# Double-buffered selection matrices in the GNN segment-sum pipeline, with three layer buffers relocated to make room

A Trainium2 kernel in raw Bass, reviewed for correctness before it was run.

## The reference

~~~python
import numpy as np
import jax
import jax.numpy as jnp
def _softmax(x, axis=-1):
    return jax.nn.softmax(x, axis=axis)
def _gelu(x):
    return jax.nn.gelu(x, approximate=True)
def _silu(x):
    return jax.nn.silu(x)
def _sigmoid(x):
    return jax.nn.sigmoid(x)
def _layernorm(x, axis=-1, eps=1e-05):
    m = jnp.mean(x, axis=axis, keepdims=True)
    v = jnp.var(x, axis=axis, keepdims=True)
    return (x - m) / jnp.sqrt(v + eps)
def _scatter_add(tgt, idx, src, axis=0):
    return tgt.at[idx].add(src)
def _segment_sum(src, seg, n):
    return jax.ops.segment_sum(src, seg, n)
kernel_name = 'mk_gnn_ffn_d1_gnn_r8_4796fd'
def setup_inputs(seed: int=0):
    np.random.seed(seed)
    _w = jnp.asarray
    def _rec_inputs():
        import jax
        import jax.numpy as jnp
        _gk = jax.random.key(seed)
        x = -8.776e-05 + 1 * jax.random.normal(jax.random.fold_in(_gk, 1), (6250, 512), jnp.float32)
        src = jax.random.randint(jax.random.fold_in(_gk, 2), (100000,), 0, 6250, jnp.int32)
        dst = jax.random.randint(jax.random.fold_in(_gk, 3), (100000,), 0, 6250, jnp.int32)
        _o = jnp.argsort(dst, stable=True)
        src = src[_o]
        dst = dst[_o]
        return (x, src, dst)
    x, src, dst = _rec_inputs()
    def _L0_gnn_setup():
        import jax, jax.numpy as jnp
        import numpy as np
        N, E, D = (1250, 20000, 512)
        def _sage_layer(h, src, dst, W_self, W_neigh, b, n_nodes):
            agg = jax.ops.segment_sum(h[src], dst, num_segments=n_nodes)
            deg = jax.ops.segment_sum(jnp.ones_like(dst, dtype=h.dtype), dst, num_segments=n_nodes)
            h_neigh = agg / jnp.maximum(deg, 1.0)[:, None]
            return jax.nn.relu(h @ W_self + h_neigh @ W_neigh + b)
        key = jax.random.key(seed)
        ks = jax.random.split(key, 8)
        scale = 1.0 / np.sqrt(D)
        return {'feats': jax.random.normal(ks[0], (N, D), dtype=jnp.float32), 'src': jax.random.randint(ks[1], (E,), 0, N, dtype=jnp.int32), 'dst': jax.random.randint(ks[2], (E,), 0, N, dtype=jnp.int32), 'W_self1': jax.random.normal(ks[3], (D, D), dtype=jnp.float32) * scale, 'W_neigh1': jax.random.normal(ks[4], (D, D), dtype=jnp.float32) * scale, 'b1': jnp.zeros((D,), dtype=jnp.float32), 'W_self2': jax.random.normal(ks[5], (D, D), dtype=jnp.float32) * scale, 'W_neigh2': jax.random.normal(ks[6], (D, D), dtype=jnp.float32) * scale, 'b2': jnp.zeros((D,), dtype=jnp.float32)}
    _L0_gnn_all = _L0_gnn_setup()
    _L0_gnn_in = {k: v for k, v in _L0_gnn_all.items() if k in ('W_self1', 'W_neigh1', 'b1', 'W_self2', 'W_neigh2', 'b2')}
    del _L0_gnn_all
    def _L0_ffn_setup():
        import jax, jax.numpy as jnp
        import numpy as np
        EPS = 1e-05
        TOP_K = 2
        def _moe_forward(x, Wg, W1, b1, W2, b2, gamma, beta):
            B, S, D = x.shape
            xf = x.reshape(-1, D)
            logits = xf @ Wg
            topv, topi = jax.lax.top_k(logits, TOP_K)
            gate_w = jax.nn.softmax(topv, axis=-1)
            h = jax.nn.relu(jnp.einsum('td,edh->teh', xf, W1) + b1[None])
            y = jnp.einsum('teh,ehd->ted', h, W2) + b2[None]
            mu = jnp.mean(y, axis=-1, keepdims=True)
            var = jnp.mean((y - mu) ** 2, axis=-1, keepdims=True)
            y = (y - mu) / jnp.sqrt(var + EPS) * gamma[None] + beta[None]
            y_sel = jnp.take_along_axis(y, topi[:, :, None], axis=1)
            out = jnp.sum(gate_w[:, :, None] * y_sel, axis=1)
            return out.reshape(B, S, D)
        key = jax.random.key(seed)
        ks = jax.random.split(key, 8)
        B, S, D, H, E = (4, 256, 512, 512, 8)
        sd = lambda fan_in: 1.0 / np.sqrt(fan_in)
        x = jax.random.normal(ks[0], (B, S, D), dtype=jnp.float32)
        Wg = jax.random.uniform(ks[1], (D, E), jnp.float32, -sd(D), sd(D))
        W1 = jax.random.uniform(ks[2], (E, D, H), jnp.float32, -sd(D), sd(D))
        b1 = jax.random.uniform(ks[3], (E, H), jnp.float32, -sd(D), sd(D))
        W2 = jax.random.uniform(ks[4], (E, H, D), jnp.float32, -sd(H), sd(H))
        b2 = jax.random.uniform(ks[5], (E, D), jnp.float32, -sd(H), sd(H))
        gamma = jnp.ones((E, D), jnp.float32)
        beta = jnp.zeros((E, D), jnp.float32)
        return {'x': x, 'Wg': Wg, 'W1': W1, 'b1': b1, 'W2': W2, 'b2': b2, 'gamma': gamma, 'beta': beta}
    _L0_ffn_all = _L0_ffn_setup()
    _L0_ffn_in = {k: v for k, v in _L0_ffn_all.items() if k in ('Wg', 'W1', 'b1', 'W2', 'b2', 'gamma', 'beta')}
    del _L0_ffn_all
    return {'x': x, 'src': src, 'dst': dst, 'L0_gnn_W_self1': _L0_gnn_in['W_self1'], 'L0_gnn_W_neigh1': _L0_gnn_in['W_neigh1'], 'L0_gnn_b1': _L0_gnn_in['b1'], 'L0_gnn_W_self2': _L0_gnn_in['W_self2'], 'L0_gnn_W_neigh2': _L0_gnn_in['W_neigh2'], 'L0_gnn_b2': _L0_gnn_in['b2'], 'L0_ffn_Wg': _L0_ffn_in['Wg'], 'L0_ffn_W1': _L0_ffn_in['W1'], 'L0_ffn_b1': _L0_ffn_in['b1'], 'L0_ffn_W2': _L0_ffn_in['W2'], 'L0_ffn_b2': _L0_ffn_in['b2'], 'L0_ffn_gamma': _L0_ffn_in['gamma'], 'L0_ffn_beta': _L0_ffn_in['beta']}
def reference(x, src, dst, L0_gnn_W_self1, L0_gnn_W_neigh1, L0_gnn_b1, L0_gnn_W_self2, L0_gnn_W_neigh2, L0_gnn_b2, L0_ffn_Wg, L0_ffn_W1, L0_ffn_b1, L0_ffn_W2, L0_ffn_b2, L0_ffn_gamma, L0_ffn_beta):
    import jax
    import jax.numpy as jnp
    def _L0_gnn_ref(feats, src, dst, W_self1, W_neigh1, b1, W_self2, W_neigh2, b2):
        import jax, jax.numpy as jnp
        import numpy as np
        N, E, D = (1250, 20000, 512)
        def _sage_layer(h, src, dst, W_self, W_neigh, b, n_nodes):
            agg = jax.ops.segment_sum(h[src], dst, num_segments=n_nodes)
            deg = jax.ops.segment_sum(jnp.ones_like(dst, dtype=h.dtype), dst, num_segments=n_nodes)
            h_neigh = agg / jnp.maximum(deg, 1.0)[:, None]
            return jax.nn.relu(h @ W_self + h_neigh @ W_neigh + b)
        n_nodes = feats.shape[0]
        h = _sage_layer(feats, src, dst, W_self1, W_neigh1, b1, n_nodes)
        h = _sage_layer(h, src, dst, W_self2, W_neigh2, b2, n_nodes)
        return h
    def _L0_ffn_ref(x, Wg, W1, b1, W2, b2, gamma, beta):
        import jax, jax.numpy as jnp
        import numpy as np
        EPS = 1e-05
        TOP_K = 2
        def _moe_forward(x, Wg, W1, b1, W2, b2, gamma, beta):
            B, S, D = x.shape
            xf = x.reshape(-1, D)
            logits = xf @ Wg
            topv, topi = jax.lax.top_k(logits, TOP_K)
            gate_w = jax.nn.softmax(topv, axis=-1)
            h = jax.nn.relu(jnp.einsum('td,edh->teh', xf, W1) + b1[None])
            y = jnp.einsum('teh,ehd->ted', h, W2) + b2[None]
            mu = jnp.mean(y, axis=-1, keepdims=True)
            var = jnp.mean((y - mu) ** 2, axis=-1, keepdims=True)
            y = (y - mu) / jnp.sqrt(var + EPS) * gamma[None] + beta[None]
            y_sel = jnp.take_along_axis(y, topi[:, :, None], axis=1)
            out = jnp.sum(gate_w[:, :, None] * y_sel, axis=1)
            return out.reshape(B, S, D)
        return _moe_forward(x, Wg, W1, b1, W2, b2, gamma, beta)
    x = x + _L0_gnn_ref(_layernorm(x, axis=-1), src, dst, L0_gnn_W_self1, L0_gnn_W_neigh1, L0_gnn_b1, L0_gnn_W_self2, L0_gnn_W_neigh2, L0_gnn_b2)
    x = x + _L0_ffn_ref(_layernorm(x, axis=-1)[None], L0_ffn_Wg, L0_ffn_W1, L0_ffn_b1, L0_ffn_W2, L0_ffn_b2, L0_ffn_gamma, L0_ffn_beta)[0]
    return x
_drawn_inputs = setup_inputs
def setup_inputs(seed=0):
    import zlib
    import numpy as np
    out = dict(_drawn_inputs(seed))
    spreads = {'L0_gnn_b1': (0.0, 0.1),
     'L0_gnn_b2': (0.0, 0.1),
     'L0_ffn_gamma': (1.0, 0.2),
     'L0_ffn_beta': (0.0, 0.1)}
    factors = {}
    for name, (base, spread) in spreads.items():
        noise = np.random.default_rng([zlib.crc32(name.encode()), seed]).standard_normal(out[name].shape)
        drawn = base * np.exp(spread * noise) if base else spread * noise
        out[name] = jnp.asarray(drawn.astype(out[name].dtype))
    for name, factor in factors.items():
        out[name] = (out[name] * factor).astype(out[name].dtype)
    return out
~~~

## The kernel before

This version passed the check below.

Parts that the change does not touch are left out, as marked.

~~~python
from contextlib import ExitStack
import numpy as np
import concourse.bass as bass
from concourse import mybir
F32 = mybir.dt.float32
F32R = mybir.dt.float32r
F16 = mybir.dt.float16
BF16 = mybir.dt.bfloat16
I32 = mybir.dt.int32
U32 = mybir.dt.uint32
ALU = mybir.AluOpType
ACT = mybir.ActivationFunctionType
AX = mybir.AxisListType
P = 128
N, D, E = 6250, 512, 100000
NE = 8
KC = D // P
NT = -(-N // P)
LAST = N - P
EPS = 1e-5
PACK = 1024
ST = 17
EB, EP = 7, 112
ET = EB * EP
ETP = ET + ST
FAR = 1.0e6
TT = -(-E // P)
SLOTS = 28
FLY = 14
BATCH = 4
assert SLOTS % FLY == 0 and SLOTS % BATCH == 0
LAG = ST + BATCH - 1
assert LAG % BATCH == 0 and SLOTS > LAG + BATCH
SELW = 3
NSEL = -(-ST // SELW)
SEG0 = 1
HEAD = (4, 5)
UP = 2.0 ** 11
EXPONENT = 0x7F800000
LN_ROWS = 4
LN_CH = -(-N // (P * LN_ROWS))
LN_BUF = 4
LN_IN = 5
LN_LEFT = N - (LN_CH - 1) * P * LN_ROWS
assert 0 < LN_LEFT <= P
EVEN = 96
TE = NT + 1
REGION = TE * P
COLS = NE * TE
DUP = NT * P - N
MID = N // 2
AHEAD = 2
LEAST = 2
YT = 2 * NT + LEAST * NE + 1
TQ = YT + 1
LQ = AHEAD + YT + TE
NB = NE * KC
def start_of(g):
    return min(g * P, LAST)
def build(nc, x, src, dst, w_self1, w_neigh1, b1, w_self2, w_neigh2, b2, Wg, W1, eb1, W2, eb2, gamma, beta, out):
    xn_d = nc.dram_tensor("xn_scratch", (N, 2 * D), F16, kind="Internal").ap()
    h1_d = nc.dram_tensor("h1_scratch", (N, 2 * D), F16, kind="Internal").ap()
    xn2_d = nc.dram_tensor("xn2_scratch", (N, D), F32, kind="Internal").ap()
    gate_d = nc.dram_tensor("gate_scratch", (N, NE), F32, kind="Internal").ap()
    wsplit_d = nc.dram_tensor("expert_weights_scratch", (NB, P, 2, 2, D), F32, kind="Internal").ap()
    with ExitStack() as ctx:
        def sem(name):
            return ctx.enter_context(nc.semaphore(name))
        def sbc(c, name, shape, dt=F32):
            return c.enter_context(nc.sbuf_tensor(name, shape, dt))
# ... lines 71 to 118 left out
        store_all = sb("store_all", [P, 32, D])
        rows, w_raw = store_all[:, 0:SLOTS].bitcast(F16), store_all[:, 24:32].rearrange("p (m k) n -> p m k n", m=2)
        raw_blocks = store_all[:, SLOTS:SLOTS + 2]
        bias_all = sb("bias", [2, 2, D], F32R)
# ... lines 123 to 126 left out
        run = sb("run", [P, NE])
        with ExitStack() as c1:
            ln_in = [store_all[:, i * LN_ROWS:(i + 1) * LN_ROWS] for i in range(LN_IN)]
            ln_out = [store_all[:, LN_IN * LN_ROWS:(LN_IN + 1) * LN_ROWS].bitcast(F16) if i < 1 else
                      sbc(c1, f"ln_out{i}", [P, LN_ROWS, 2 * D], F16)[:] for i in range(LN_BUF)]
            ln_bst = [sbc(c1, f"ln_bst{i}", [P, LN_ROWS, 6]) for i in range(2)]
            ln_mv = [sbc(c1, f"ln_mv{i}", [P, LN_ROWS, 2]) for i in range(2)]
# ... lines 134 to 159 left out
            bias_t = ln_out[1][0:2, 0:2, :].bitcast(F32)
            w_max = sbc(c1, "w_max", [P, 1])
            w_min = sbc(c1, "w_min", [P, 1])
            w_abs = sbc(c1, "w_abs", [P, 1])
            b_max = sbc(c1, "b_max", [2, 1])
            b_min = sbc(c1, "b_min", [2, 1])
            b_abs = sbc(c1, "b_abs", [2, 1])
            f_wide = sbc(c1, "f_wide", [NT, EP])
            n_wide = sbc(c1, "n_wide", [NT, EP])
            base = sbc(c1, "base", [EP, NT])
            ahead = sbc(c1, "ahead", [EP, NT, EB])
            in_win = sbc(c1, "in_win", [EP, NT, EB])
            in_more = cmp_m
            need = sbc(c1, "need", [EP, EB])
            rank_i = sbc(c1, "rank_i", [P, NE, TE], I32)
            col_i = sbc(c1, "col_i", [P, COLS], I32)
            part_i = sbc(c1, "part_i", [P, 1], I32)
            part = sbc(c1, "part", [P, 1])
            ecol_i = sbc(c1, "ecol_i", [P, NE, NE], I32)
            erow_i = sbc(c1, "erow_i", [P, NE, NE], I32)
            ecol = sbc(c1, "ecol", [P, NE, NE])
            erow = sbc(c1, "erow", [P, NE, NE])
        with ExitStack() as c2:
            of_experts = sbc(c2, "of_experts", [P, 6 * 1024])
            sel = sbc(c2, "sel", [P, ST + 1, P], F16)
            iota_g = sbc(c2, "iota_g", [P, 2, P])
            pair = sbc(c2, "pair", [P, 2 * D], F16)
            agg_s = sbc(c2, "agg_s", [P, D])
            self_t = sbc(c2, "self_t", [P, 2 * D], F16)
            aT = sbc(c2, "aT", [P, 2, KC, P], F32R)
            sT = sbc(c2, "sT", [P, 2, KC, P], F32R)
            x2_t = sbc(c2, "x2_t", [P, D])
            h_t = x2_t
            x_t, xn2_t = w_raw[:, 1, 0], w_raw[:, 1, 1]
            w_both = sbc(c2, "w_both", [P, 2, 2, D], F32R)
            w_hi, w_lo = w_both[:, 0], w_both[:, 1]
            oh_r1 = sbc(c2, "oh_r1", [P, P], F32R)
            oh_flat = w_both[:].rearrange("p h m n -> p (h m n)")
            out_oh = oh_flat[:, 0:NE * P].rearrange("p (e r) -> p e r", e=NE)
            oh_c = [oh_flat[:, NE * P + j * COLS:NE * P + (j + 1) * COLS] for j in range(2)]
            oh_r = [oh_flat[:, NE * P + 2 * COLS:NE * P + 2 * COLS + P], oh_r1[:]]
            xT = w_raw[:, 1, 2].rearrange("p (k n) -> p k n", k=KC)
            deg_m = sbc(c2, "deg_m", [P, 1])
            bst = sbc(c2, "bst", [P, 6])
            mv = sbc(c2, "mv", [P, 2])
            std = sbc(c2, "std", [P, 1])
            rstd = sbc(c2, "rstd", [P, 1])
            nmr = sbc(c2, "nmr", [P, 1])
            lg = sbc(c2, "lg", [P, NE])
            mx8 = sbc(c2, "mx8", [P, NE])
            ix8 = sbc(c2, "ix8", [P, NE], U32)
            e01 = sbc(c2, "e01", [P, 2])
            mask = sbc(c2, "mask", [P, 2, NE])
# ... lines 213 to 226 left out
            ebase = sbc(c2, "ebase", [P, NE])
        with ExitStack() as c3:
            m_x2, m_y2 = store_all[:, 13:15], store_all[:, 15:17]
            m_h, m_yb, m_n, m_ng = (store_all[:, i] for i in range(4))
# ... lines 231 to 260 left out
        ps = ctx.enter_context(nc.psum_tensor("ps", [P, 8, 512], F32))
        aT_p, xT_p = (ps[:, i, :] for i in (2, 5))
        dense_p = [ps[:, i, :] for i in (4, 3)]
        agg_p = [ps[:, i, :] for i in range(2)]
        deg_p = [ps[:, 6 + i, 0:2] for i in range(2)]
        sT_p = xT_p
        bound_p = ps[:, 3, 2 * P:3 * P]
# ... lines 268 to 304 left out
        s_rdeg2 = sem("s_rdeg2")
        names = ("iota sel selx arr slot seg segx node rdeg0 rdeg evac aggT aggHi aggLo self selfT selfHi "
                 "selfLo selfUsed dense relu res store xt bst mv std rstd nmr xn2 xT xTc logit lg mx ix e01 mask both pref "
                 "run prod place oh listed xst").split()
        L = [{n: sem(f"s{l + 1}_{n}") for n in names if (n not in ("rdeg0", "rdeg", "relu") if l else n not in
# ... lines 310 to 313 left out
        M = {n: sem(f"m_{n}") for n in ("xT xHi xLo h hc hT hr hHi hLo y yb bst mv std r rg b norm gam out "
# ... lines 315 to 317 left out
        CONST, CONSTV = 24, 26
        SPARE = 6
        PLACE = 5
        TAB_DONE = 36
        BOUNDED = 5
        SCALED = BOUNDED + 8
        NEED_DONE = 34
        EXPERT = 16 * (2 * KC + 3)
        GATED = 8
        STORED = 16 * (NT + 1)
        CNT_DONE = 13
        ENDS = CNT_DONE - 3
        LISTED = 2 * NE + 2
        block = ctx.enter_context(nc.Block())
        def value(eng, cell, top):
            return eng.value_load(cell, min_val=0, max_val=top)
        def all_tiles(eng):
            return eng.value_load(tab_tiles[0:1, NE:NE + 1], min_val=2 * NT, max_val=YT - 2)
        def last_but_one(eng):
            return eng.value_load(tab_end[0:1, 0:1], min_val=2 * NT - 2, max_val=YT - 4)
        def weights_hi(act, n, par):
            act.wait_ge(s_raw, n * 32 + 32)
# ... lines 340 to 348 left out
        def ln_rows(c):
            return range(LN_ROWS if c < LN_CH - 1 else 1)
        def all_xn(eng):
            for i in range(LN_BUF):
                eng.wait_ge(s_xn[i], 16 * (len(range(i, LN_CH, LN_BUF)) + (i == (LN_CH - 1) % LN_BUF)))
        def biases(dve):
            dve.wait_ge(s_brow, 32)
            dve.wait_ge(s_xn[1], 16 * len(range(1, LN_CH, LN_BUF)))
            dve.tensor_copy(bias_all[:], bias_raw[:]).then_inc(s_bstep, 1)
            dve.wait_ge(s_bstep, 1)
            dve.tensor_scalar(bias_t[:], bias_all[:].bitcast(F32), rsel[:, 1:2], None, ALU.mult).then_inc(s_bstep, 1)
            dve.tensor_scalar(bias_raw[:], bias_raw[:], rsel[:, 0:1], None, ALU.mult).then_inc(s_bstep, 1)
            dve.wait_ge(s_bstep, 3)
            dve.tensor_tensor(bias_all[:], bias_t[:], bias_raw[:], ALU.add).then_inc(s_bstep, 1)
            dve.wait_ge(s_bstep, 4)
        def weights_ready(dve, n):
            dve.wait_ge(s_wlo, n * 2 + 2)
            dve.sem_inc(s_wset, 1)
        def alone(eng, semaphore, v):
            eng.wait_ge(semaphore, v)
            eng.sem_inc(s_passed, 1)
        def within(v, top):
            return v if isinstance(v, int) else v.with_bounds(min_val=0, max_val=top)
        def layer(eng, l, hooks, step=None, ahead=0, opening=None, tail=None, loop_end=None, early=None, drain=None):
            head = HEAD[l]
            def cell(t, i):
                return t[0:1, i:i + 1] if isinstance(i, int) else t[0:1, bass.ds(i, 1)]
            def tiles_of(g):
                packed = value(eng, cell(tab_tile, g), ET * PACK + ET)
                return within(packed // PACK, ET), within(packed % PACK, ET)
            def tile(g, p, more={}):
                steps = step and not (isinstance(g, int) and g + ahead >= NT)
                if steps:
                    t0, n = tiles_of(g + ahead)
                if opening:
                    opening(g, p)
                for k in range(ST + 1):
                    for f, d in hooks.get(k, []):
                        if not isinstance(g, int) or g >= max(d, 0):
                            f(g - d, (p - d) % 2)
                    for f in more.get(k, []):
                        f(g - head, p)
                    if k < ST and steps:
                        step(k, g + ahead, (p + ahead) % 2, None, t0 + k)
                if step:
                    if ahead:
                        t0, n = tiles_of(g)
                    with eng.If_lt(eng.to_reg(0), eng.to_reg(n)):
                        x0 = value(eng, cell(tab_extra, g), NT * ET)
                        with eng.Fori(0, n) as j:
                            step(ST, g, p, x0 + j, within(t0 + ST + j, ETP - 1))
                        if loop_end:
                            loop_end(x0 + n)
                if tail:
                    tail(g, p)
            def pairs(g0, g1, more={}):
                with eng.Fori(0, (g1 - g0) // 2) as i:
                    for h in range(2):
                        tile(i * 2 + (g0 + h), (g0 + h) % 2, more)
            if ahead:
                t0, n = tiles_of(0)
                for k in range(ST):
                    step(k, 0, 0, None, t0 + k)
            for g in range(head):
                tile(g, g % 2)
            if early:
                pairs(head, head + NB, early)
            loop0 = head + (NB if early else 0)
            loop1 = loop0 + (NT - 2 - loop0) // 2 * 2
            pairs(loop0, loop1)
            for g in range(loop1, NT):
                tile(g, g % 2)
            if drain:
                drain(NT - 1)
                return
            for g in range(NT, NT + max(d for fs in hooks.values() for _, d in fs)):
                for k in sorted(hooks):
                    for f, d in hooks[k]:
                        if g - d < NT:
                            f(g - d, (g - d) % 2)
        def of_half(t, q):
            return t[:, q % 2] if isinstance(q, int) else \
                t[:, bass.ds(q % 2, 1), :].rearrange("p a d -> p (a d)")
        def slot_of(t):
            return rows[:, bass.ds(t % SLOTS, 1), :].rearrange("p a d -> p (a d)")
        def own_rows(n):
            return (slice(DUP, DUP + EVEN), slice(DUP + EVEN, P)) if isinstance(n, int) and n == NT - 1 else \
                (slice(0, P),)
        def rows_at(t, n):
            return t[start_of(n):start_of(n) + P, :] if isinstance(n, int) else t[bass.ds(n * P, P), :]
        @block.sync
        def _(sp):
            def chunk_of(t, c):
                r0 = c * P * LN_ROWS
                return t[r0:r0 + P * LN_ROWS, :].rearrange("(p j) d -> p j d", p=P) if c < LN_CH - 1 else \
                    t[r0:N, :].rearrange("(p j) d -> p j d", j=1)
            def parts(c):
                return (slice(0, P),) if c < LN_CH - 1 else (slice(0, EVEN), slice(EVEN, LN_LEFT))
            def load_chunk(c):
                for r in parts(c):
                    sp.dma_start(ln_part(ln_in[c % LN_IN], c)[r], chunk_of(x, c)[r]).then_inc(s_ln_in[c % LN_IN], 16)
            def store_chunk(c):
                sp.wait_ge(s_ln_out, c + 1)
                for r in parts(c):
                    sp.dma_start(chunk_of(xn_d, c)[r], ln_part(ln_out[c % LN_BUF], c)[r]).then_inc(s_xn[c % LN_BUF], 16)
            def load_set(n, wa, wb):
                if not (isinstance(n, int) and n == 0):
                    sp.wait_ge(s_wset, n)
                sp.dma_start(w_raw[:, 0], wa.rearrange("(k p) n -> p k n", p=P)).then_inc(s_raw, 16)
# ... lines 458 to 463 left out
            for c in range(LN_CH):
# ... lines 465 to 467 left out
                if c == 2:
                    load_set(0, w_neigh1, w_self1)
                    for i, b in enumerate((b1, b2)):
                        sp.dma_start(bias_raw[:, i], brow(b).to_broadcast([2, D])).then_inc(s_brow, 16)
            load_set(1, w_neigh2, w_self2)
            def load_expert(e, par, landed=None):
                for k in range(KC):
                    for h in range(2):
                        sp.dma_start(wts_e[:, par, k, h].bitcast(F32), wsplit_d[e * KC + k, :, h] if isinstance(e, int) else
                                     wsplit_d[bass.ds(e * KC + k, 1), :, h].rearrange("a p m n -> (a p) m n")) \
                            .then_inc(s_expert[par], 16)
                        if landed is not None:
                            alone(sp, s_expert[par], landed + 16 * (2 * k + h + 1))
            def load_rows_of(e, par):
                at = (lambda t: t[e:e + 1]) if isinstance(e, int) else (lambda t: t[bass.ds(e, 1)])
                for i, d in enumerate((eb2, gamma, beta)):
                    sp.dma_start(gbb[:, par, i], at(d).to_broadcast([P, D])).then_inc(s_expert[par], 16)
            def arrived(l, b, j):
                sp.wait_ge(s_rows[j % FLY], (b * (SLOTS // FLY) + j // FLY + 1) * 16 + l * 16 * len(range(j % FLY, TT, FLY)))
                sp.sem_inc(L[l]["arr"], 1)
            def freed(l, b, j):
                S = L[l]
                m = b * (SLOTS // BATCH) + (j - LAG) // BATCH
                packed = value(sp, tab_need[0:1, m:m + 1] if isinstance(m, int) else
                               tab_need[0:1, bass.ds(within(m, ET // BATCH - 1), 1)], NT * (ST + 1) * PACK)
                sp.wait_ge(S["seg"], packed // PACK + SEG0)
                sp.wait_ge(S["segx"], packed % PACK + 1)
                sp.sem_inc(S["slot"], BATCH)
            def forward(l, b, j):
                arrived(l, b, j)
                if j % BATCH == 0 and (not isinstance(b, int) or b * SLOTS + j >= LAG):
                    freed(l, b, j)
            for l in range(2):
# ... lines 501 to 506 left out
                for j in range(SLOTS):
                    forward(l, 0, j)
                with sp.Fori(1, TT // SLOTS) as b:
                    for j in range(SLOTS):
                        forward(l, b, j)
# ... lines 512 to 540 left out
        def _(pool):
            k = [0]
            def did(ins, wait=False):
                k[0] += 1
                ins.then_inc(s_const, 1)
# ... lines 546 to 576 left out
            for l, rows_d in ((0, xn_d), (1, h1_d)):
                S = L[l]
# ... lines 579 to 618 left out
            def scatter(q, half):
# ... lines 620 to 623 left out
                pool.indirect_dma_start(out, bass.IndirectOffsetOnAxis(ap=idx_s[:, half:half + 1], axis=0), m_y2[:, half], None,
                                        compute_op=ALU.add).then_inc(M["scat"], 16)
            def tile_m(q, half, pair):
                gather_x(q + 3, 1 - half)
                gather_gates(q, half)
# ... lines 629 to 673 left out
        def _(act):
# ... lines 675 to 711 left out
            for l in range(2):
                S = L[l]
# ... lines 714 to 885 left out
        def _(dve):
            kv = [0]
            def didv(ins, wait=False):
                kv[0] += 1
                ins.then_inc(s_constv, 1)
# ... lines 891 to 987 left out
            def tables():
                dve.wait_ge(s_edges, 128)
                t(dve.tensor_copy(ed_f[:, 0], ed_i[:, 0]), wait=False)
                t(dve.tensor_copy(ed_f[:, 1], ed_i[:, 1]))
                t(dve.tensor_reduce(out=t_max[:], in_=ed_f[:, 1], axis=AX.X, op=ALU.max), wait=False)
                t(dve.tensor_reduce(out=t_min[:], in_=ed_f[:, 1], axis=AX.X, op=ALU.min))
                over_g = lambda a: a.unsqueeze(1).to_broadcast([EP, NT, EB])
# ... lines 995 to 1003 left out
            def tables2():
                dve.wait_ge(s_tabT, 1)
                t(dve.tensor_reduce(out=first_g[:], in_=ps[0:NT, 4, 0:EP], axis=AX.X, op=ALU.min), wait=False)
                t(dve.tensor_reduce(out=end_g[:], in_=ps[0:NT, 4, P:P + EP], axis=AX.X, op=ALU.max))
                t(dve.tensor_tensor(span_g[:], end_g[:], first_g[:], ALU.subtract))
                t(dve.tensor_scalar(n_g2[:], span_g[:], -float(ST), 0.0, ALU.add, ALU.max))
                t(dve.tensor_scalar(f_wide[:], onesq[0:NT, 0:EP], first_g[:, 0:1], None, ALU.mult), wait=False)
                t(dve.tensor_scalar(n_wide[:], onesq[0:NT, 0:EP], n_g2[:, 0:1], None, ALU.mult))
                dve.wait_ge(s_tabT, 2)
                for j in range(2):
                    dstl = srcT if j == 0 else dstT
                    t(dve.tensor_copy(dstl[:, 0:4 * EP], ps[:, 2 * j, 0:4 * EP]), wait=False)
                    t(dve.tensor_copy(dstl[:, 4 * EP:ET], ps[:, 2 * j + 1, 0:3 * EP]), wait=False)
                dve.wait_ge(s_tabT, 3)
                t(dve.tensor_copy(tab_extra[:], ps[0:1, 5, 0:NT + 1]), wait=False)
                t(dve.tensor_copy(f_row[:], ps[0:1, 5, P:P + NT]), wait=False)
                t(dve.tensor_copy(n_row[:, 0:NT], ps[0:1, 5, 2 * P:2 * P + NT]))
                t(dve.scalar_tensor_tensor(out=tab_tile[:], in0=f_row[:], scalar=float(PACK), in1=n_row[:, 0:NT],
                                           op0=ALU.mult, op1=ALU.add), wait=False)
                over_b = lambda a: a.unsqueeze(2).to_broadcast([EP, NT, EB])
                tiles = tid[:].unsqueeze(1).to_broadcast([EP, NT, EB])
                b_first, b_extra, b_more = (ps[0:EP, 6, i * P:i * P + NT] for i in range(3))
                t(dve.tensor_tensor(ahead[:], tiles, over_b(b_first), ALU.subtract), wait=False)
                t(dve.scalar_tensor_tensor(out=base[:], in0=iota[0:EP, 0:NT], scalar=float(ST * PACK), in1=b_extra,
                                           op0=ALU.mult, op1=ALU.add))
                t(dve.tensor_scalar(in_win[:], ahead[:], 1.0, float(ST), ALU.add, ALU.min), wait=False)
                t(dve.tensor_scalar(in_more[:], ahead[:], float(1 - ST), 0.0, ALU.add, ALU.max))
                t(dve.tensor_tensor(in_more[:], in_more[:], over_b(b_more), ALU.min))
                t(dve.scalar_tensor_tensor(out=in_win[:], in0=in_win[:], scalar=float(PACK), in1=in_more[:],
                                           op0=ALU.mult, op1=ALU.add))
                t(dve.tensor_tensor(in_win[:], in_win[:], over_b(base[:]), ALU.add))
                t(dve.scalar_tensor_tensor(out=in_win[:], in0=ahead[:], scalar=0.0, in1=in_win[:],
                                           op0=ALU.is_ge, op1=ALU.mult))
                t(dve.tensor_reduce(out=need[:], in_=in_win[:].rearrange("p g b -> p b g"), axis=AX.X, op=ALU.max))
            def tables3():
                dve.wait_ge(s_tabT, 4)
                part1 = 4 * EP // BATCH
                t(dve.tensor_copy(tab_need[:, 0:part1],
                                  ps[0:1, 7, 0:4 * EP].rearrange("a (m b) -> a m b", b=BATCH)[:, :, BATCH - 1]), wait=False)
                t(dve.tensor_copy(tab_need[:, part1:], ps[0:1, 4, 0:3 * EP]
                                  .rearrange("a (m b) -> a m b", b=BATCH)[:, :, BATCH - 1]))
# ... lines 1045 to 1071 left out
            for l in range(2):
                S = L[l]
# ... lines 1074 to 1079 left out
                    dve.wait_ge(L[0]["store"], STORED)
                    dve.wait_ge(s_wst, 32 * NB + 1)
                    dve.wait_ge(s_const, CONST + 2)
                    dve.tensor_copy(ebase[:], ebase_i[:]).then_inc(s_constv, 1)
                    dve.tensor_copy(tq[:], tq_i[:]).then_inc(s_constv, 1)
                    dve.wait_ge(s_constv, CONSTV + 1)
                    dve.wait_ge(L[0]["rdeg"], NT)
                    dve.tensor_scalar(rdeg2[:], rdeg[:], re2[:, 0:1], None, ALU.mult).then_inc(s_rdeg2, 1)
                    dve.tensor_copy(run[:], ebase[:]).then_inc(s_constv, 1)
                    dve.wait_ge(s_constv, CONSTV + 3)
                def tile_iota(g, p):
                    dve.tensor_scalar(iota_g[:, p, :], iota[:], start_col[:, g:g + 1] if isinstance(g, int) else
                                      start_col[:, bass.ds(g, 1)], None, ALU.add).then_inc(S["iota"], 1)
                def next_iota(g, p):
                    dve.wait_ge(S["sel"], g * NSEL)
                    tile_iota(g + 1, 1 - p)
                def selections(k, g, p, x, t):
                    if k % SELW and k < ST:
                        return
                    if k == 0:
                        dve.wait_ge(S["iota"], g + 1)
                    w = min(SELW, ST - k) if k < ST else 1
                    if k == ST:
                        dve.wait_ge(S["segx"], x + 1)
                    elif not (isinstance(g, int) and g == 0):
                        dve.wait_ge(S["seg"], (g - 1) * ST + (k + w + SEG0))
                    dve.tensor_tensor(
                        sel[:, k:k + w, :], iota_g[:, p, :].unsqueeze(1).to_broadcast([P, w, P]),
                        dstT[:, bass.ds(t, w)].unsqueeze(2).to_broadcast([P, w, P]), ALU.is_equal) \
                        .then_inc(S["sel"] if k < ST else S["selx"], 1)
                def loop_end(x1):
                    alone(dve, S["selx"], x1)
                def degree(g, p):
                    dve.wait_ge(S["node"], g + 1)
                    dve.tensor_scalar(deg_m[:], deg_p[p][:, 0:1], UP, None, ALU.max).then_inc(S["rdeg0"], 1)
                def over_degree(g, p):
                    dve.wait_ge(S["rdeg0"], g + 1)
                    dve.reciprocal(rdeg[:, g:g + 1] if isinstance(g, int) else rdeg[:, bass.ds(g, 1)],
                                   deg_m[:]).then_inc(S["rdeg"], 1)
                def low_half(n, p):
                    dve.wait_ge(S["relu"], n + 1)
                    dve.tensor_tensor(pair[:, D:2 * D], h_t[:], pair[:, 0:D], ALU.subtract).then_inc(S["res"], 1)
                def self_lo(n, p):
                    dve.wait_ge(S["selfHi"], n + 1)
                    dve.tensor_tensor(sT[:, 1].rearrange("p k n -> p (k n)"), sT_p,
                                      sT[:, 0].rearrange("p k n -> p (k n)").bitcast(F32),
                                      ALU.subtract).then_inc(S["selfLo"], 1)
                def agg_lo(n, p):
                    dve.wait_ge(S["aggHi"], n + 1)
                    dve.tensor_tensor(aT[:, 1].rearrange("p k n -> p (k n)"), aT_p,
                                      aT[:, 0].rearrange("p k n -> p (k n)").bitcast(F32),
                                      ALU.subtract).then_inc(S["aggLo"], 1)
# ... lines 1132 to 1167 left out
                def numbers(n, p):
                    one = (lambda a: a[:, :, n:n + 1]) if isinstance(n, int) else (lambda a: a[:, :, bass.ds(n, 1)])
                    dve.tensor_copy(one(top2[:]), mx8[:, 0:2].unsqueeze(2))
                    dve.wait_ge(S["ix"], n + 1)
                    dve.tensor_scalar(of_node(n), ix8[:, 0:2], col_of(nobody, n), None, ALU.add).then_inc(S["e01"], 1)
                def masks(n, p):
                    dve.wait_ge(S["e01"], n + 1)
                    dve.wait_ge(S["pref"], n)
                    dve.tensor_tensor(mask[:], iota[:, 0:NE].unsqueeze(1).to_broadcast([P, 2, NE]),
                                      of_node(n).unsqueeze(2).to_broadcast([P, 2, NE]), ALU.is_equal) \
                        .then_inc(S["mask"], 1)
                def places(n, p):
                    dve.wait_ge(S["pref"], n + 1)
                    dve.wait_ge(S["run"], n)
                    dve.tensor_tensor(prod[:, :, 0, :], mask[:], pre_p[:, 0:NE].unsqueeze(1).to_broadcast([P, 2, NE]),
                                      ALU.mult)
                    dve.tensor_tensor(prod[:, :, 1, :], mask[:], run[:].unsqueeze(1).to_broadcast([P, 2, NE]),
                                      ALU.mult).then_inc(S["prod"], 1)
                    if isinstance(n, int) and n < 2:
# ... lines 1187 to 1221 left out
                def one_hot(j):
                    def step(n, p):
                        dve.wait_ge(S["place"], n * PLACE + 5)
                        dve.wait_ge(S["listed"], n)
# ... lines 1226 to 1385 left out
            qT = all_tiles(dve)
            def tile_m(q, half, pair):
                two = not isinstance(q, int) or q >= 2
                if two:
                    e = expert_before(q - 1)
                    add_b2(q - 2, e)
                    m_stats(q - 2)
                    m_gate(q - 2, e, half, pair * 16)
                    m_moments(q - 2)
                if not isinstance(q, int) or q >= 1:
                    h_lo(q - 1)
                if two:
# ... lines 1398 to 1402 left out
            for q in range(4):
                tile_m(q, q % 2, q // 2)
            with dve.Fori(2, within(qT // 2, YT // 2)) as q2:
                for half in range(2):
                    tile_m(q2 * 2 + half, half, q2)
# ... lines 1408 to 1422 left out
        def _(pe):
# ... lines 1424 to 1447 left out
            pe.matmul(bound_p, b_wide, ident[:], start=True, stop=True).then_inc(s_boundP, 1)
            def product(out_ap, w, lhs, chunks, stop, start=False):
                for k in chunks:
                    for a, b in ((0, 0), (1, 0), (0, 1)):
                        i = pe.matmul(out_ap, lhs[:, a, k, :], w[:, b, k, :],
                                      start=start and k == chunks[0] and (a, b) == (0, 0),
                                      stop=stop and k == chunks[-1] and (a, b) == (0, 1))
                return i
            pe.wait_ge(s_tab, TAB_DONE)
            pe.wait_ge(s_wg, 32)
            pe.transpose(ps[:, 5, 0:NB], b1_rows[:], ident[0:NB, 0:NB]).then_inc(s_b1P, 1)
            for l in range(2):
                S = L[l]
                pe.sem_inc(S["seg"], SEG0)
                pe.sem_inc(S["segx"], 1)
                def opening(g, p):
                    if not (isinstance(g, int) and g < 2):
                        pe.wait_ge(S["evac"], g - 1)
                def sums(k, g, p, x, t):
                    if k == ST:
                        pe.wait_ge(S["selx"], x + 1)
                        alone(pe, S["arr"], t + 1)
                    elif k % SELW == 0:
                        pe.wait_ge(S["sel"], g * NSEL + (k // SELW + 1))
                        alone(pe, S["arr"], t + min(SELW, ST - k))
                    if l == 0:
                        pe.matmul(deg_p[p], sel[:, k, :], up_col[:], start=k == 0, stop=False)
                    row = slot_of(t)
                    pe.matmul(agg_p[p], sel[:, k, :], row[:, 0:D], start=k == 0, stop=False)
                    pe.matmul(agg_p[p], sel[:, k, :], row[:, D:2 * D], start=False, stop=False) \
                        .then_inc(S["seg"] if k < ST else S["segx"], 1)
                def closing(g, p):
                    if l == 0:
                        pe.matmul(deg_p[p], zero2[:], zero_row[:, 0:2], start=False, stop=True)
                    pe.matmul(agg_p[p][:, 0:2], zero2[:], zero_row[:, 0:2], start=False, stop=True).then_inc(S["node"], 1)
                def self_t_t(n, p):
                    pe.wait_ge(S["self"], n * 16 + 16)
                    pe.wait_ge(S["selfLo"], n)
                    if l == 1 and not (isinstance(n, int) and n < 2):
                        pe.wait_ge(S["xTc"], n - 1)
                    for k in range(KC):
                        for h in range(2):
                            i = pe.matmul(sT_p[:, k * P:(k + 1) * P], self_t[:, h * D + k * P:h * D + (k + 1) * P],
                                          down[l][:], start=h == 0, stop=h == 1)
                    i.then_inc(S["selfT"], 1)
                def agg_t(n, p):
                    pe.wait_ge(S["evac"], n + 1)
                    pe.wait_ge(S["aggLo"], n)
                    for k in range(KC):
                        i = pe.transpose(aT_p[:, k * P:(k + 1) * P], agg_s[:, k * P:(k + 1) * P], ident[:])
                    i.then_inc(S["aggT"], 1)
                def dense(k):
                    def step(n, p):
                        if k == 0:
                            if not (isinstance(n, int) and n < 2):
                                pe.wait_ge(S["res" if l else "relu"], n - 1)
                            elif l == 0:
                                pe.wait_ge(s_bound, SCALED)
                            pe.wait_ge(s_wset, l + 1)
                            pe.matmul(dense_p[p], one2[:], bias[l], start=True, stop=False)
                            pe.wait_ge(S["selfLo"], n + 1)
                        if k == KC:
# ... lines 1510 to 1513 left out
                        if k == 2 * KC - 1:
                            i.then_inc(S["dense"], 1)
                    return step
                def xT_t(n, p):
                    pe.wait_ge(S["xn2"], n + 1)
# ... lines 1519 to 1531 left out
                def prefix(n, p):
                    pe.wait_ge(S["both"], n + 1)
                    pe.wait_ge(S["run"], n)
                    if isinstance(n, int) and n < 2:
                        pe.wait_ge(s_pick, n * SPARE + 2)
                        if n:
                            pe.matmul(other_p, onesq, out_m[:, 0, :], start=True, stop=False)
                        pe.matmul(other_p, upper[:], out_m[:, n, :], start=n == 0, stop=True)
                    for c, ahead_of in ((0, upper_r), (NE, onesq_r)):
                        i = pe.matmul(pre_p[:, c:c + NE], ahead_of[:], out_s[:], start=True, stop=True)
                    i.then_inc(S["pref"], 1)
                def place_ids(n, p):
# ... lines 1544 to 1548 left out
                    if isinstance(n, int) and n < 2:
                        pe.wait_ge(s_pick, (n + 1) * SPARE)
                        for e in range(NE):
                            i = pe.matmul(spare_p[:, e, :], out_oh[:, e, :], id_two[:, n, :], start=False, stop=False)
                        i.then_inc(s_tabT, 1)
                if l == 1:
# ... lines 1555 to 1608 left out
            x_t_m(0, 0, 16)
            def tile_m(q, half, pair):
                e, e_before = (0, 0) if isinstance(q, int) and q < LEAST else experts_of(q)
                if not isinstance(q, int) or q >= 1:
# ... lines 1613 to 1629 left out
_INS = ['x', 'src', 'dst', 'L0_gnn_W_self1', 'L0_gnn_W_neigh1', 'L0_gnn_b1', 'L0_gnn_W_self2', 'L0_gnn_W_neigh2',
        'L0_gnn_b2', 'L0_ffn_Wg', 'L0_ffn_W1', 'L0_ffn_b1', 'L0_ffn_W2', 'L0_ffn_b2', 'L0_ffn_gamma', 'L0_ffn_beta']
def kernel(**inputs):
# ... lines 1633 to 1636 left out
    for name in _INS:
        a = np.ascontiguousarray(inputs[name])
        arrays[f"in_{name}"] = a
        args.append(nc.dram_tensor(f"in_{name}", a.shape, mybir.dt.from_np(a.dtype), kind="ExternalInput").ap())
    args.append(nc.dram_tensor("out_0", (N, D), F32, kind="ExternalOutput").ap())
# ... lines 1642 to 1645 left out
~~~

## The change

The vector engine builds one-hot selection matrices that the tensor engine uses to sum gathered edge rows. `sel` now has two halves of `ST` places, chosen by tile parity, plus one shared place for extra edge tiles. The vector engine can therefore prepare tile g+1 while the tensor engine still reads tile g, with one wait per tile instead of one per group of three. The first extra selection of a tile moves to the start of that tile, and `pair`, `self_t` and `agg_s` become views of the `of_experts` reservation to pay for the larger buffer.

~~~diff
--- before.py
+++ after.py
@@ -180,13 +180,13 @@
             ecol = sbc(c1, "ecol", [P, NE, NE])
             erow = sbc(c1, "erow", [P, NE, NE])
         with ExitStack() as c2:
             of_experts = sbc(c2, "of_experts", [P, 6 * 1024])
-            sel = sbc(c2, "sel", [P, ST + 1, P], F16)
+            sel = sbc(c2, "sel", [P, 2 * ST + 1, P], F16)
             iota_g = sbc(c2, "iota_g", [P, 2, P])
-            pair = sbc(c2, "pair", [P, 2 * D], F16)
-            agg_s = sbc(c2, "agg_s", [P, D])
-            self_t = sbc(c2, "self_t", [P, 2 * D], F16)
+            pair = of_experts[:, 0:D].bitcast(F16)
+            agg_s = of_experts[:, 2 * D:3 * D]
+            self_t = of_experts[:, D:2 * D].bitcast(F16)
             aT = sbc(c2, "aT", [P, 2, KC, P], F32R)
             sT = sbc(c2, "sT", [P, 2, KC, P], F32R)
             x2_t = sbc(c2, "x2_t", [P, D])
             h_t = x2_t
@@ -377,10 +377,14 @@
                 packed = value(eng, cell(tab_tile, g), ET * PACK + ET)
                 return within(packed // PACK, ET), within(packed % PACK, ET)
             def tile(g, p, more={}):
                 steps = step and not (isinstance(g, int) and g + ahead >= NT)
+                if ahead:
+                    e0, n = tiles_of(g)
+                    with eng.If_lt(eng.to_reg(0), eng.to_reg(n)):
+                        step(ST, g, p, value(eng, cell(tab_extra, g), NT * ET), within(e0 + ST, ETP - 1))
                 if steps:
-                    t0, n = tiles_of(g + ahead)
+                    t0, m = tiles_of(g + ahead)
                 if opening:
                     opening(g, p)
                 for k in range(ST + 1):
                     for f, d in hooks.get(k, []):
@@ -389,17 +393,19 @@
                     for f in more.get(k, []):
                         f(g - head, p)
                     if k < ST and steps:
                         step(k, g + ahead, (p + ahead) % 2, None, t0 + k)
-                if step:
-                    if ahead:
-                        t0, n = tiles_of(g)
+                if ahead:
                     with eng.If_lt(eng.to_reg(0), eng.to_reg(n)):
                         x0 = value(eng, cell(tab_extra, g), NT * ET)
-                        with eng.Fori(0, n) as j:
+                        with eng.Fori(1, n) as j:
+                            step(ST, g, p, x0 + j, within(e0 + ST + j, ETP - 1))
+                        loop_end(x0 + n)
+                elif step:
+                    with eng.If_lt(eng.to_reg(0), eng.to_reg(m)):
+                        x0 = value(eng, cell(tab_extra, g), NT * ET)
+                        with eng.Fori(0, m) as j:
                             step(ST, g, p, x0 + j, within(t0 + ST + j, ETP - 1))
-                        if loop_end:
-                            loop_end(x0 + n)
                 if tail:
                     tail(g, p)
             def pairs(g0, g1, more={}):
                 with eng.Fori(0, (g1 - g0) // 2) as i:
@@ -428,8 +434,10 @@
                             f(g - d, (g - d) % 2)
         def of_half(t, q):
             return t[:, q % 2] if isinstance(q, int) else \
                 t[:, bass.ds(q % 2, 1), :].rearrange("p a d -> p (a d)")
+        def place_of(k, p):
+            return p * ST + k if k < ST else 2 * ST
         def slot_of(t):
             return rows[:, bass.ds(t % SLOTS, 1), :].rearrange("p a d -> p (a d)")
         def own_rows(n):
             return (slice(DUP, DUP + EVEN), slice(DUP + EVEN, P)) if isinstance(n, int) and n == NT - 1 else \
@@ -1100,12 +1108,13 @@
                         dve.wait_ge(S["iota"], g + 1)
                     w = min(SELW, ST - k) if k < ST else 1
                     if k == ST:
                         dve.wait_ge(S["segx"], x + 1)
-                    elif not (isinstance(g, int) and g == 0):
-                        dve.wait_ge(S["seg"], (g - 1) * ST + (k + w + SEG0))
+                    elif k == 0 and not (isinstance(g, int) and g < 2):
+                        dve.wait_ge(S["seg"], (g - 1) * ST + SEG0)
+                    s = place_of(k, p)
                     dve.tensor_tensor(
-                        sel[:, k:k + w, :], iota_g[:, p, :].unsqueeze(1).to_broadcast([P, w, P]),
+                        sel[:, s:s + w, :], iota_g[:, p, :].unsqueeze(1).to_broadcast([P, w, P]),
                         dstT[:, bass.ds(t, w)].unsqueeze(2).to_broadcast([P, w, P]), ALU.is_equal) \
                         .then_inc(S["sel"] if k < ST else S["selx"], 1)
                 def loop_end(x1):
                     alone(dve, S["selx"], x1)
@@ -1469,13 +1478,14 @@
                         alone(pe, S["arr"], t + 1)
                     elif k % SELW == 0:
                         pe.wait_ge(S["sel"], g * NSEL + (k // SELW + 1))
                         alone(pe, S["arr"], t + min(SELW, ST - k))
+                    s = place_of(k, p)
                     if l == 0:
-                        pe.matmul(deg_p[p], sel[:, k, :], up_col[:], start=k == 0, stop=False)
+                        pe.matmul(deg_p[p], sel[:, s, :], up_col[:], start=k == 0, stop=False)
                     row = slot_of(t)
-                    pe.matmul(agg_p[p], sel[:, k, :], row[:, 0:D], start=k == 0, stop=False)
-                    pe.matmul(agg_p[p], sel[:, k, :], row[:, D:2 * D], start=False, stop=False) \
+                    pe.matmul(agg_p[p], sel[:, s, :], row[:, 0:D], start=k == 0, stop=False)
+                    pe.matmul(agg_p[p], sel[:, s, :], row[:, D:2 * D], start=False, stop=False) \
                         .then_inc(S["seg"] if k < ST else S["segx"], 1)
                 def closing(g, p):
                     if l == 0:
                         pe.matmul(deg_p[p], zero2[:], zero_row[:, 0:2], start=False, stop=True)
~~~

## The check

The check is the build for the chip, then a run in the instruction-level simulator with its race detector on. The run must end, and the outputs must be finite and agree with the reference within bounds. The ways it can end:

A. it passes
B. a data race: two accesses to the same memory (SBUF, PSUM or DRAM) that nothing orders, a PSUM bank conflict among them
C. a semaphore race: a wait that different increments can meet, or an increment or clear that is not ordered with a wait and can change what the wait sees
D. deadlock or hang: instructions wait on each other for ever, whether the build finds the cycle, the simulator stops, or the run times out
E. NaN or inf turns up in an output or on the way
F. wrong values: finite, but they differ from the reference by more than the check allows
G. a read of memory that was never written or still holds another tile's data, or an access out of bounds
H. the build refuses the kernel: no space, an operand or instruction that the hardware rules do not allow, or a check of the builder such as low-precision accumulation
I. the chip stops the program with an error

## The review, before the run

**Selection halves.** DVE writes `sel[:, s:s + w, :]` and PE reads `sel[:, s, :]`. Both use `place_of(k, p)`, and p is a Python integer in every call. Tile g reuses the half of tile g-2.
- The new wait is `(g - 1) * ST + SEG0`. For g=2 it is 18, which is the initial 1 plus tile 0's 17 increments. For g=3 it is 35, so tiles 0 and 1 are done.
- `seg` sits on the last matmul of each step, so the degree and high-half reads precede it.
- Waiting only at k=0 is enough, because later DVE writes follow in program order.
- Tiles 0 and 1 skip the wait. In layer 2 the earlier `dve.wait_ge(L[0]["store"], STORED)` covers layer 1's last readers.

**Counts.** DVE still posts NSEL=6 `sel` increments per tile (k=0,3,6,9,12,15). PE waits for `g * NSEL + (k // SELW + 1)`. These match.

**Extra place 34 (`2 * ST`).** DVE waits `segx >= x + 1` before each write, and PE waits `selx >= x + 1`. Trip 0 is issued at the tile's start, trips 1..n-1 at its end, so n increments as before. PE still runs 0..m-1, with `t0` and `m` taken for its own tile because its `ahead` is 0.

**`iota_g`.** The extra of tile g reads half p, and `next_iota(g)` writes half 1-p. That half's last reader, the extras of tile g-1, is drained by `loop_end(x0 + n)`. The Vector engine page of the Trainium skill warns that program order alone does not protect a same-engine read after write. The explicit `iota` wait at k=0 of tile g has already run before its extra.

**Deadlock.** At the start of tile g, DVE may now wait for PE's extras of tile g-1. Their selections were issued during DVE tile g-1. PE hooks before step 16 of that tile already had to be satisfied by DVE hooks of tile g-1, because the old `seg` waits were stricter. Only a PE hook at k=17 needing DVE's k=0 hook of the next tile could close a cycle. None is visible. Otherwise `seg` waits are only relaxed.

**Zero-trip loop.** A tile group averages about 2048 edges, so its span is usually 17 tiles and sometimes 18, and n is mostly 0 or 1. With n=1, `eng.Fori(1, n)` must run no trips. The old loop ran at least once under its `If_lt` guard, so the visible code does not prove this case. A bottom-tested loop would post a spurious `selx`.

**Space and shapes.** `sel` grows from 4608 to 8960 bytes per partition (+4352). Three 2048-byte tensors leave, so the net is -1792. `of_experts[:, 0:D].bitcast(F16)` gives 1024 fp16 columns, as required. The largest place index is 34 of 35. `within(e0 + ST + j, ETP - 1)` stays inside `dstT`.

**Relocated buffers (least trust).** `of_experts` opens the c2 region, at the address where c1 puts `ln_out[1]` and where c3 starts.
- Against c1: `pair` and `self_t` cover fp32 columns 0:1024 of `ln_out[1]`, where `bias_t` lives on partitions 0 and 1. `agg_s` starts at column 1024 and misses it. `self_t` comes from `xn_d`, so its load should follow the `xn` stores. It must also follow `biases`, whose own last step is drained by `s_bstep` 4. The old `self_t` also overlaid c1 space, so some setup ordering should exist already, but the wait on the load is not shown.
- `agg_s` and `pair` are written only after the gathers and the dense product, well after setup.
- Against c3: `agg_s` and `self_t` live to the end of layer 2. If expert rows are prefetched into this range during layer 2, nothing in the change orders the two. The buffers chosen are all written after the normalisation stores, which suggests the reservation was considered free for both layers.

**Remaining layout shift.** Tensors after `sel` move relative to c1. `sel` and `iota_g` are written by DVE after its own table stages, which wait on PE through `s_tabT`.

**Numerics.** Same matmuls in the same order on the same operands, so no rounding changes.

The visible protocol is consistent. The remaining doubt is the overlay and the one-trip extra loop.

A 50%, B 27%, C 3%, D 8%, E 1%, F 5%, G 2%, H 3%, I 1%

Forecast: A

## The result

The version failed with a data race.

~~~text
RaceCondition: Single-core race (core 0)
WRITE(iota_g) without proper synchronization with prior op READ(iota_g) which is DVE instruction #1191, but this WRITE is only synchronized with DVE instructions through #1189.
Prior Instruction I-11539 : DVE TensorTensor out=[dt.float16@sel_set+4352:[[4480, 128], [1, 128]]] in=[dt.float32@iota_g_set+128:[[256, 128], [1, 128]], dt.float32@dstT_set:R[DVE_tmp_11548][[801, 128], [1, 1], [0, 128]]] op=AluOpType.is_equal  update:S[s2_selx]++1
Current Instruction I-11612 : DVE TensorScalarPtr out=[dt.float32@iota_g_set+128:[[256, 128], [1, 128]]] in=[dt.float32@iota_set:[[128, 128], [1, 128]], dt.float32@start_col_set:R[DVE_tmp_11613][[50, 128], [1, 1]]] op0=AluOpType.add reverse0=False op1=AluOpType.bypass reverse1=False apply_transpose=False is_tensor_scalar_addr=False is_scalar_tensor_tensor=False is_tensor_tensor_scan=False negate_second_output=False  update:S[s2_iota]++1
~~~

## The repair

A later version passed the same check. Against the failing version:

~~~diff
--- before.py
+++ after.py
@@ -391,20 +391,21 @@
                         if not isinstance(g, int) or g >= max(d, 0):
                             f(g - d, (p - d) % 2)
                     for f in more.get(k, []):
                         f(g - head, p)
                     if k < ST and steps:
                         step(k, g + ahead, (p + ahead) % 2, None, t0 + k)
                 if ahead:
                     with eng.If_lt(eng.to_reg(0), eng.to_reg(n)):
                         x0 = value(eng, cell(tab_extra, g), NT * ET)
-                        with eng.Fori(1, n) as j:
-                            step(ST, g, p, x0 + j, within(e0 + ST + j, ETP - 1))
+                        with eng.If_lt(eng.to_reg(1), eng.to_reg(n)):
+                            with eng.Fori(1, n) as j:
+                                step(ST, g, p, x0 + j, within(e0 + ST + j, ETP - 1))
                         loop_end(x0 + n)
                 elif step:
                     with eng.If_lt(eng.to_reg(0), eng.to_reg(m)):
                         x0 = value(eng, cell(tab_extra, g), NT * ET)
                         with eng.Fori(0, m) as j:
                             step(ST, g, p, x0 + j, within(t0 + ST + j, ETP - 1))
                 if tail:
                     tail(g, p)
             def pairs(g0, g1, more={}):
~~~

## Why

**The fault.** The change splits the extra selections of a tile into a first one at the start of `tile` and the rest at its end. The rest run in `with eng.Fori(1, n) as j:`, still under `with eng.If_lt(eng.to_reg(0), eng.to_reg(n)):`. For n = 1 that guard passes and the loop has the bounds 1 and 1. Its body evidently runs once anyway. The code before never entered such a loop, because `If_lt(0, n)` guarded `Fori(0, n)`.

**The instructions in the message.** The prior read writes `sel_set+4352`, and 4352 = 34 × 128. That is place `2 * ST`, used only when `k == ST`. It updates `s2_selx` and reads `iota_g_set+128`, which is half p = 1. The later write goes to the same half and updates `s2_iota`, so it is `tile_iota`. Its `start_col` index is a register, so g is a loop value.

**The counts**, for a tile G with n = 1 and no surplus so far:
- The first extra raises `selx` from x0 to x0 + 1.
- The surplus trip has x = x0 + 1 and waits for `segx` ≥ x0 + 2. `segx` starts at 1, so the tensor engine reaches that value with its extra x0. The wait is met and nothing hangs.
- The surplus trip reads `iota_g[:, p]` and raises `selx` to x0 + 2.
- `loop_end(x0 + n)` waits for x0 + 1. The first extra already gave that, so the surplus read is not drained.

The vector engine selects one tile ahead, which is inferred because the prologue fills only tile 0. In the next tile, `next_iota(G+1)` writes half p again. Its own wait, `dve.wait_ge(S["sel"], g * NSEL)`, asks for (G+1) × 6 and covers only the selections of tiles 0 to G. Those were issued before tile G's extras. Other waits had carried the ordering to #1189, and the read is #1191.

The first extra is an unlikely candidate for that read. After it, in the same tile, the k = 0 selection waits for an `iota` increment. The lines that place `next_iota` are left out; if it is a hook of the same tile, that increment comes from a write placed after the first extra.

**The repair.** The added `with eng.If_lt(eng.to_reg(1), eng.to_reg(n)):` skips the loop when n = 1. The first extra is then the only increment, and `loop_end` waits for exactly it. For n ≥ 2 the loop makes n − 1 trips, as the counts require. The other changed lines are the loop and its body indented under the guard. This is a cure, because it removes the surplus instruction and its increment rather than adding a wait behind them. The halves of `sel`, the relocated `pair`, `agg_s` and `self_t`, and the tensor engine's loop are the same in the version that passed.

**Not settled.** No printed line shows how `Fori` handles equal bounds. One forced trip is inferred from the message, the counts and the fact that the guard alone repaired it. The failing tile's number and n are not shown, nor is the wait that set the horizon at #1189. Layer 1 contains the same loop. Why the report came from layer 2 is open. The `rdeg0` self-wait in `over_degree`, whose semaphore only layer 1 has, is one candidate.

## On a chip

The reported read feeds a surplus matrix that the tensor engine does not take in that tile, and nothing shown says a later write on the vector engine overtakes it, so harm from that pair alone is not shown. If the surplus trip runs on a chip too, its `selx` increment would leave the tensor engine one count ahead at `pe.wait_ge(S["selx"], x + 1)`, so a later extra could be summed from place 34 before its real selection is written. Whether other waits prevent that was not run.

## The review in hindsight

The review found the spot and kept it as a remaining doubt, but did not follow it further. It wrote: "With n=1, `eng.Fori(1, n)` must run no trips", and added that "A bottom-tested loop would post a spurious `selx`". It also worked out that n is mostly 0 or 1, so n = 1 is the ordinary case whenever a tile has extras. Its other steps nevertheless relied on "n increments as before", and it gave its least trust to the relocated buffers and forecast A.

The unchecked step is under `iota_g`: "drained by `loop_end(x0 + n)`". That holds only if `selx` reaches x0 + n with the last extra. Carrying the spurious increment into that sentence gives x0 + 2 against a wait for x0 + 1, hence a read that this wait does not drain before `next_iota` writes the half again. That is the race, letter B.

The code gave a warning before any run. The loop before the change paired `If_lt(0, n)` with `Fori(0, n)`, and the tensor engine's loop after it pairs the same two on `m`, so the guard tests the loop's own lower bound. The new loop starts at 1 under a guard that tests 0. The review does not say how much of its 27% on B rested on this loop; the overlay, which it trusted least, was not the cause.

## What to carry to other kernels

When a loop with a run-time bound has its first trip peeled off, check that the guard tests the new lower bound and count the case where no trips remain. Do not assume that an empty range runs no trips. If a semaphore serves as a drain, compare its count with the wait value in that case too: one surplus increment lets the wait pass early and can leave the last access unordered. When a review has named a condition it cannot prove, follow it into every later step that relies on that count.
